# A change to a kernel

A Trainium2 kernel in raw Bass. Each change is traced through the code before it is run; then its result is given, and at the end why.

## The inputs

From the reference program:

~~~python
kernel_name = 'mk_prb_d1_jaxref_r4_38bd3c'
_drawn_inputs = setup_inputs
def setup_inputs(seed: int=0):
    np.random.seed(seed)
    _w = jnp.asarray
    def _L0_attn_setup():
        import jax, jax.numpy as jnp
        import numpy as np
        K_FACTOR = 0.5
        key = jax.random.key(seed)
        k1, k2, k3, k4 = jax.random.split(key, 4)
        B, S, H, I = (1, 512, 1024, 2752)
        x = jax.random.normal(k1, (B, S, H), dtype=jnp.float32)
        w_gate = jax.random.normal(k2, (I, H), dtype=jnp.float32) * 0.02
        w_up = jax.random.normal(k3, (I, H), dtype=jnp.float32) * 0.02
        w_down = jax.random.normal(k4, (H, I), dtype=jnp.float32) * 0.02
        return {'x': x, 'w_gate': w_gate, 'w_up': w_up, 'w_down': w_down}
    _L0_attn_in = _L0_attn_setup()
    def _L0_ffn_setup():
        import jax, jax.numpy as jnp
        import numpy as np
        HID, INT, LAT, NE, K = (1024, 2048, 512, 8, 2)
        LN_EPS = 1e-05
        def _layernorm(x, gamma, beta):
            mu = jnp.mean(x, axis=-1, keepdims=True)
            var = jnp.var(x, axis=-1, keepdims=True)
            return (x - mu) * jax.lax.rsqrt(var + LN_EPS) * gamma + beta
        key = jax.random.key(seed)
        ks = jax.random.split(key, 8)
        s = lambda d: 1.0 / np.sqrt(d)
        return {'hidden_states': jax.random.normal(ks[0], (4, 512, HID), jnp.float32), 'gate_w': jax.random.normal(ks[1], (HID, NE), jnp.float32) * s(HID), 'up_w': jax.random.normal(ks[2], (HID, INT), jnp.float32) * s(HID), 'down_w': jax.random.normal(ks[3], (INT, HID), jnp.float32) * s(INT), 'fc1_w': jax.random.normal(ks[4], (HID, LAT), jnp.float32) * s(HID), 'fc2_w': jax.random.normal(ks[5], (LAT, HID), jnp.float32) * s(LAT), 'expert_w': jax.random.normal(ks[6], (LAT, LAT), jnp.float32), 'ln_gamma': jnp.ones((HID,), jnp.float32), 'ln_beta': jnp.zeros((HID,), jnp.float32)}
    _L0_ffn_in = _L0_ffn_setup()
    _d = {'L0_attn_x': _L0_attn_in['x'], 'L0_attn_w_gate': _L0_attn_in['w_gate'], 'L0_attn_w_up': _L0_attn_in['w_up'], 'L0_attn_w_down': _L0_attn_in['w_down'], 'L0_ffn_gate_w': _L0_ffn_in['gate_w'], 'L0_ffn_up_w': _L0_ffn_in['up_w'], 'L0_ffn_down_w': _L0_ffn_in['down_w'], 'L0_ffn_fc1_w': _L0_ffn_in['fc1_w'], 'L0_ffn_fc2_w': _L0_ffn_in['fc2_w'], 'L0_ffn_expert_w': _L0_ffn_in['expert_w'], 'L0_ffn_ln_gamma': _L0_ffn_in['ln_gamma'], 'L0_ffn_ln_beta': _L0_ffn_in['ln_beta']}
    _x0 = _d['L0_attn_x']
    _d['L0_attn_x'] = jax.random.normal(jax.random.fold_in(jax.random.key(seed), 1), (4, 512, 1024), dtype=_x0.dtype)
    del _x0
    return _d
def setup_inputs(seed=0):
    import zlib
    import numpy as np
    out = dict(_drawn_inputs(seed))
    spreads = {'L0_ffn_ln_gamma': (1.0, 0.2), 'L0_ffn_ln_beta': (0.0, 0.1)}
    factors = {}
    for name, (base, spread) in spreads.items():
        noise = np.random.default_rng([zlib.crc32(name.encode()), seed]).standard_normal(out[name].shape)
        drawn = base * np.exp(spread * noise) if base else spread * noise
        out[name] = jnp.asarray(drawn.astype(out[name].dtype))
    for name, factor in factors.items():
        out[name] = (out[name] * factor).astype(out[name].dtype)
    return out
~~~

## The kernel

This version passes the check below. Parts that the changes do not touch are left out, as marked.

~~~python
from collections import namedtuple
from contextlib import ExitStack
import numpy as np
import concourse.bass as bass
from concourse import mybir
F32 = mybir.dt.float32
F32R = mybir.dt.float32r
I32 = mybir.dt.int32
U8 = mybir.dt.uint8
BF16 = mybir.dt.bfloat16
I16 = mybir.dt.int16
ALU = mybir.AluOpType
ACT = mybir.ActivationFunctionType
AX = mybir.AxisListType
P = 128
N = 512
TOKENS, HID = 2048, 1024
GATED, SHARED, LATENT, EXPERTS = 2752, 2048, 512, 8
KEPT = GATED - GATED // 2
EPS = 1e-5
TILES = N // P
BLOCKS = TOKENS // N
HK = HID // P
HALF = HK // 2
LK = LATENT // P
GK = -(-GATED // P)
LAST = GATED - (GK - 1) * P
PAD = P - LAST
assert PAD == LAST
GC = -(-GATED // N)
TAIL = GATED - (GC - 1) * N
SC = SHARED // N
RING = 6
EXTRA = 4
RAW = 4
LAG = 4
BITS = 31
COUNTS = 6
NEAR = 3
# ... lines 40 to 52 stand in the diff
_tail = (("gate", GC - 1), HK)
_middle = [(("latent", 0), HK), (("hidden", 0), HK), (("hidden", 1), HK),
           (("routed", 0), LK), (("routed", 1), LK), (("shared", 0), HK), (("shared", 1), HK),
# ... lines 56 to 61 stand in the diff
def _first_pair(p):
    found = []
    for n in range(4 * HALF):
# ... lines 65 to 73 stand in the diff
                source = ("mixed", p, k, int(right[1]) - 1)
            else:
                source = (PAIRS[p][int(right[2]) - 1], k + HALF * (int(right[1]) - 1))
            found.append(Granule(("fast", p), HALF * q + k, ("fast", p, q), range(2), k == 0, k == HALF - 1, source))
    return found
def _plain(name, n):
    return [Granule(name, k, name, range(TILES), k == 0, k == n - 1, (name, k)) for k in range(n)]
class Plan:
    def __init__(self, b):
        later = b > 0
        found = _plain(*_tail) if later else []
        for p in range(FAST[b] if later else FIRST_PAIRS):
            found += _fast_pair(p) if later else _first_pair(p)
# ... lines 87 to 99 stand in the diff
        for m, g in enumerate(found):
            self.start.setdefault(g.key, m)
            if g.closes:
# ... lines 103 to 111 stand in the diff
        self.read_up_at = {end[key] + (2 if key[1] in (0, GROUPS[-1]) else LAG): key for key in end if key[0] == "up"}
        if later:
# ... lines 114 to 119 left out
            self.signs_at = {end["fast", p, q] + FAST_LAG + 3: (p, q) for p in range(UP_PAIR) for q in (5, 6)}
# ... lines 121 to 146 stand in the diff
        else:
# ... lines 148 to 150 left out
            self.turned_at.update({out0 + c: [c] for c in range(AHEAD, GK)})
# ... lines 152 to 157 stand in the diff
        self.turn_tokens_at = {out1 + TURN_AFTER[t] + LAG: t for t in range(TILES)}
# ... lines 159 to 163 left out
TURN_LEAD = 5
FIRST_SEARCH = 76
# ... lines 166 to 171 stand in the diff
AT = {bm: g for g, bm in enumerate(STREAM)}
FIRST = [("token", 0), ("token", 1), ("weights", 0), ("token", 2), ("token", 3), ("weights", 1)]
FIRST_AT, _m = {}, 0
# ... lines 175 to 179 left out
def bank_of(b, key):
    if key[0] == "fast":
        _, p, q, j = key
# ... lines 183 to 189 stand in the diff
    return 4 * PLANS[b].sets[key[:2]] + key[2]
def tokens_after(b, m):
    k = m - PLANS[b].out1
    return TURN_AFTER.index(k) if k in TURN_AFTER and b + 1 < BLOCKS else None
FILLED, USE, USED = {}, {}, []
_uses, _used = list(FIRST_USES), 0
for _b, _m in STREAM:
# ... lines 197 to 207 left out
def filled(b, key):
    return FILLED[b, key]
def emptied(b, key):
    bank, use = USE[b, key]
    return bank, 1 + use + 1
def granule_read(eng, granule_used, bank_filled, g):
    b, m = STREAM[g]
    granule = PLANS[b].granules[m]
# ... lines 216 to 219 left out
HIGH_FROM = {"latent": 0, "hidden": LK, "turn": LK + SC * TILES, "token": LK + SC * TILES + GK}
# ... lines 221 to 229 stand in the diff
NS = TILES - NV
# ... lines 231 to 233 left out
assert NEAR == 3
# ... lines 235 to 253 stand in the diff
        _next = (_s + 1) % RING
    SLOT.append(_s)
    BEFORE.append(_last.get(_s))
    _last[_s] = _g
# ... lines 258 to 262 left out
_stores, _last, _raws = [0] * RING, {}, [0] * (2 * RAW)
for _m, _g in enumerate(FIRST_PLAN.granules):
    _stores[SLOT[_m]] += _g.source in LOADED_AGAIN
    STORES.append(_stores[SLOT[_m]])
    _s = _m % (2 * RAW) if _g.step[0] == "pair" else _m % RAW
    RAW_SLOT.append(_s)
    RAW_BEFORE.append(_last.get(_s))
    _last[_s] = _m
# ... lines 271 to 279 left out
OWN_LOADS = {at + i: (n, i) for n, at in OWN_FROM.items() for i in range(4)}
# ... lines 281 to 289 stand in the diff
    _g = PLANS[_b].granules[_m]
# ... lines 291 to 301 left out
# ... lines 302 to 307 stand in the diff
MAG_STEPS = (GC - 1) + 4
SETTLES = 9
def searched(k):
    return 3 if k < 0 else 3 + NV + 2 + k * (NV + SETTLES)
PICKED = searched(COUNTS - 1) + NV + 3
SEARCHES = PICKED + 2 * TILES + 9
def program(nc, x, w_gate, w_up, w_down, up_w, down_w, fc1_w, expert_w, fc2_w, gamma, beta, routed_w, y):
    ctx = ExitStack()
    with ctx:
        def sb(name, shape, dt):
            return ctx.enter_context(nc.sbuf_tensor(name, shape, dt))
        def over(name, shape, dt, offset):
            return nc.alloc_sbuf_tensor_at(name, shape, dt, offset=offset)
        def sem(name):
            return ctx.enter_context(nc.semaphore(name))
        split_w = nc.dram_tensor("split_w", (FIRST_PLAN.count, P, 2, N), F32, kind="Internal").ap()
        mixed_w = nc.dram_tensor("mixed_w", (len(PAIRS) * HALF, 4, P, N), F32, kind="Internal").ap()
# ... lines 325 to 328 left out
        u_at = a_at + size
        rows_at = u_at + size
# ... lines 331 to 333 left out
        acc = over("acc", [P, TILES, HID], F32, acc_at)
# ... lines 335 to 338 left out
        hidden = [over(f"hidden{i}", [P, HK, N], F32R, u_at + i * HK * N * 4) for i in range(2)]
# ... lines 340 to 342 left out
        latent = [first_latent] + [later_latent] * (BLOCKS - 1)
# ... lines 344 to 360 left out
        a11 = [over(f"a11_{j}", [P, HALF, P], F32, signs_at + 4 * j * N) for j in range(2)]
# ... lines 362 to 367 stand in the diff
# ... lines 368 to 406 left out
        banks = [ctx.enter_context(nc.psum_tensor(f"bank{i}", [P, N], F32)) for i in range(8)]
# ... lines 408 to 417 left out
        spilled = [sem(f"spilled{i}") for i in range(4)]
# ... lines 419 to 426 left out
# ... lines 427 to 432 stand in the diff
# ... lines 433 to 435 left out
        bank_filled = sem("bank_filled")
        bank_emptied = [sem(f"bank_emptied{i}") for i in range(8)]
        operand_hi = sem("operand_hi")
# ... lines 439 to 443 left out
        search = sem("search")
        counted = sem("counted")
# ... lines 446 to 453 left out
        masked = sem("masked")
# ... lines 455 to 461 left out
        def words_of(source):
            (kind, i), k = source
            if kind in ("gate", "up"):
                width = N if i < GC - 1 else TAIL + EXPERTS + TAIL
                src = w_gate if kind == "gate" else w_up
                return src[k * P:(k + 1) * P, i * N:i * N + width], width
            if kind == "latent":
                return fc1_w[k * P:(k + 1) * P, :], N
            if kind == "hidden":
                return up_w[k * P:(k + 1) * P, i * N:(i + 1) * N], N
            if kind == "routed":
                return routed_w[k * P:(k + 1) * P, i * N:(i + 1) * N], N
            if kind == "shared":
                k += HK * (i // 2)
                return down_w[k * P:(k + 1) * P, i % 2 * N:(i % 2 + 1) * N], N
            k = CHUNKS[k]
            return w_down[k * P:(k + 1) * P, i * N:(i + 1) * N], N
# ... lines 479 to 503 left out
        def _(sp):
# ... lines 505 to 529 left out
            def load_own_mix(n, i):
# ... lines 531 to 533 left out
                src, width = words_of((PAIRS[p][i // 2], k + i % 2 * HALF))
                sp.dma_start(own[:, i, :], src).then_inc(own_loaded, 16)
# ... lines 536 to 541 stand in the diff
                sp.dma_start(gamma_all[:, :], gamma.to_broadcast([P, HID])).then_inc(consts_loaded, 16)
                sp.dma_start(beta_all[:, :], beta.to_broadcast([P, HID])).then_inc(consts_loaded, 16)
# ... lines 544 to 546 left out
            def load_back(b, c):
                sp.wait_ge(spilled[c], 16 * b)
                sp.dma_start(prod[:, 4 * c:4 * c + 4, :, :], spilled_u[c]).then_inc(up_back[c], 16)
            def load_slot(g):
# ... lines 551 to 563 stand in the diff
                        sp.wait_ge(late_stored, 64 * (n - FIRST_MIXES + 1))
                    sp.dma_start(slot_of(g)[:, 1, :].bitcast(F32), mixed_w[n, MIX_PLACE[i]]).then_inc(slot_loaded[SLOT[g]], 16)
# ... lines 566 to 592 left out
            def other_loads(b, m):
# ... lines 594 to 599 left out
                if b == 0 and m in OWN_LOADS:
# ... lines 601 to 618 stand in the diff
                    if m == plan.out1 + LAG + 2 + t:
# ... lines 620 to 655 left out
        def _(pool):
# ... lines 657 to 670 left out
            def sum_lo(b, i, j):
                columns = slice(j * P, (j + 1) * P)
                pool.wait_ge(summed, 8 * (b - 1) + 4 * j + 4)
                pool.wait_ge(sums_hi, sum_count(b, i, j))
# ... lines 675 to 680 stand in the diff
                pool.wait_ge(late_loaded, 64 * (n - FIRST_MIXES + 1))
                pool.tensor_tensor(b11, b12, b11, ALU.subtract).then_inc(late_mixes, 1)
                pool.tensor_tensor(b12, b22, b12, ALU.subtract).then_inc(late_mixes, 1)
# ... lines 684 to 687 left out
            for b in range(BLOCKS):
                plan = PLANS[b]
                for m in range(plan.count):
# ... lines 691 to 704 left out
                    if b and POOL_LO[g] > POOL_LO[g - 1]:
                        pool.wait_ge(mixed_hi, MIXED[g])
                        pool.tensor_tensor(slot_of(g)[:, 1, :], slot_of(g)[:, 1, :].bitcast(F32), slot_of(g)[:, 0, :],
                                           ALU.subtract).then_inc(pool_lo, 1)
# ... lines 709 to 714 stand in the diff
                        n = i % 2 * TILES + t
                        pool.tensor_tensor(squares[:, n, :], squares[:, n, :], squares[:, n, :],
                                           ALU.mult).then_inc(squared, 1)
# ... lines 718 to 736 left out
        def _(act):
            def split(m):
                width = width_of(FIRST_PLAN.granules[m])
                raw_here(act, m)
                slot_free(act, m)
                act.activation(slot_of(m)[:, 0, 0:width], raw_of(m)[:, 0:width], ACT.Copy).then_inc(hi_ready, 1)
# ... lines 743 to 745 left out
            def count(b, k, n, t):
                act.wait_ge(search, b * SEARCHES + searched(k))
                if b or k >= 0 or n:
                    act.wait_ge(counted, (b * (COUNTS + 1) + k + 1) * NS + n)
                if k < 0:
                    act.activation(junk_s[:, :, :], mag[:, :, t, :], ACT.Copy,
                                   accum_out=cnt[:, t:t + 1]).then_inc(counted, 1)
                else:
                    act.activation(junk_s[:, :, :], mag[:, :, t, :], ACT.Sign, scale=-1.0,
                                   bias=tried[:, 0, t:t + 1], accum_out=cnt[:, t:t + 1]).then_inc(counted, 1)
# ... lines 756 to 774 left out
            def read_fast(b, p, q):
                c, d = (name[1] for name in PAIRS[p])
                for j in range(2):
                    key = ("fast", p, q, j)
                    bank, value = emptied(b, key)
                    if q == 0:
                        act.wait_ge(bank_filled, filled(b, key))
                        act.activation(results_of(PAIRS[p][0])[:, :, j, :],
                                       banks[bank][:, :].rearrange("p (k n) -> p k n", n=P),
                                       ACT.Copy).then_inc(bank_emptied[bank], 1)
                    if q in (2, 4, 5, 6) and PAIRS[p][q in (4, 5)][0] == "gate":
                        chunk, t = {2: (c, j), 4: (d, j), 5: (d, 2 + j), 6: (c, 2 + j)}[q]
# ... lines 787 to 792 stand in the diff
# ... lines 793 to 855 left out
            for b in range(BLOCKS):
                plan = PLANS[b]
                for m in range(plan.count):
# ... lines 859 to 861 left out
                    if plan.granules[m].source[0] == "mixed":
                        act.wait_ge(slot_loaded[SLOT[g]], 16 * LOADS[g])
                        act.activation(slot_of(g)[:, 0, :], slot_of(g)[:, 1, :].bitcast(F32),
                                       ACT.Copy).then_inc(mixed_hi, 1)
# ... lines 866 to 873 stand in the diff
# ... lines 874 to 895 left out
        def _(pe):
# ... lines 897 to 927 left out
            def fast_granule(b, m):
# ... lines 929 to 944 stand in the diff
                        parts = [part[:, row, t * P:(t + 1) * P] for part in tok]
                    last = product(banks[bank_of(b, (*granule.key, j))][:, :], parts, right,
# ... lines 947 to 1031 left out
        def _(dve):
# ... lines 1033 to 1090 left out
            def mix_own(n):
# ... lines 1092 to 1095 left out
                dve.tensor_tensor(b12, b22, b12, ALU.subtract).then_inc(own_mixes, 1)
                dve.wait_ge(own_mixes, at + 1)
# ... lines 1098 to 1103 stand in the diff
                    key = ("fast", p, q, j)
                    bank, value = emptied(b, key)
                    words = banks[bank][:, :].rearrange("p (k n) -> p k n", n=P)
# ... lines 1107 to 1150 left out
            def read_step(b, name):
# ... lines 1152 to 1166 left out
                for t in range(TILES):
# ... lines 1168 to 1170 left out
                    if kind == "latent":
# ... lines 1172 to 1178 stand in the diff
                        dve.scalar_tensor_tensor(out=acc[:, t, cols], in0=banks[bank][:, :], scalar=route[:, t:t + 1],
# ... lines 1180 to 1392 left out
            for b in range(BLOCKS):
                plan = PLANS[b]
                for m in range(plan.count):
# ... lines 1396 to 1400 left out
                    if VECTOR_LOS[g] > (VECTOR_LOS[g - 1] if g else 0):
# ... lines 1402 to 1408 stand in the diff
# ... lines 1409 to 1439 left out
# ... lines 1440 to 1446 stand in the diff
                            inverse(TILES + 8 * b + t, t)
# ... lines 1448 to 1485 left out
~~~

## The check

Each version is built for the chip and then run in the instruction-level simulator with its race detector on. The run must end, and the outputs must be finite and agree with the reference within bounds. A version can fail by a data race, a semaphore race, a deadlock, NaN or inf, wrong values, a read of memory that it has not written, or a refusal by the build. The simulator fills memory that was never written with NaN and refuses most reads of bytes that still belong to an earlier tile.

## Change 1, to the kernel above

~~~diff
--- before.py
+++ after.py
@@ -40,13 +40,20 @@
 AIM = KEPT - 1 - NEAR
 ROUND = 1.5 * 2 ** 23
 PAIRS = [(("gate", 0), ("gate", 1)), (("gate", 2), ("gate", 3)), (("gate", GC - 2), ("up", GC - 2)),
-         (("up", 0), ("up", 1)), (("up", 2), ("up", 3))]
+         (("up", 0), ("up", 1)), (("up", 2), ("up", 3)),
+         (("shared", 0), ("shared", 1)), (("shared", 2), ("shared", 3))]
 FAST = [0, 5, 5, 5]
+WIDE = [False, False, True, True]
+SHARED_PAIRS = [5, 6]
 FIRST_PAIRS = 2
 UP_PAIR, SPILLED = 2, (3, 4)
 PRODUCTS = ["A11 B11", "S2 T2", "A12 B21", "S1 T1", "S4 B22", "S3 T3", "A22 T4"]
+SHARED_PRODUCTS = ["A11 B11", "S3 T3", "A12 B21", "A22 T4", "S1 T1", "S2 T2", "S4 B22"]
+SHARED_TARGETS = {"A11 B11": (11, 12, 21, 22), "S3 T3": (21, 22), "A12 B21": (11,), "A22 T4": (21,),
+                  "S1 T1": (12, 22), "S2 T2": (12, 21, 22), "S4 B22": (12,)}
 PRODUCT_BANK = [[4, 6, 0, 2, 4, 6, 0], [2, 4, 6, 4, 6, 0, 2], [4, 6, 0, 4, 6, 0, 2],
-                [4, 6, 0, 4, 6, 0, 2], [4, 6, 0, 4, 6, 0, 2]]
+                [4, 6, 0, 4, 6, 0, 2], [4, 6, 0, 4, 6, 0, 2],
+                [0, 2, 6, 4, 0, 2, 6], [0, 2, 6, 4, 0, 2, 6]]
 FAST_LAG = 6
 VECTOR_LO = "A22 T4"
 Granule = namedtuple("Granule", "step k key tiles opens closes source")
@@ -56,6 +63,7 @@
            (("hidden", 2), HK), (("hidden", 3), HK)]
 _last = [(("shared", 2), HK), (("shared", 3), HK), *((("up", c), HK) for c in range(GC - 2)), (("out", 0), GK),
          (("out", 1), GK)]
+_WIDE_STEPS = [*_middle[:2], *_middle[3:5], _middle[2], SHARED_PAIRS[0], *_middle[7:9], SHARED_PAIRS[1], *_last[-2:]]
 _later = [*_middle[1:3], _middle[0], *_middle[5:], *_last[:2], *_middle[3:5], *_last[-2:]]
 GROUPS = [GC - 2, GC - 1, *range(GC - 2)]
 CHUNKS = [c for g in GROUPS for c in range(4 * g, min(4 * g + 4, GK))]
@@ -65,9 +73,11 @@
         name, k = PAIRS[p][n % 4 // 2], n // 4 + n % 2 * HALF
         found.append(Granule(("pair", p), n, name, range(TILES), k == 0, n // 4 == HALF - 1 and n % 2 == 1, (name, k)))
     return found
+def products(p):
+    return SHARED_PRODUCTS if p in SHARED_PAIRS else PRODUCTS
 def _fast_pair(p):
     found = []
-    for q, product in enumerate(PRODUCTS):
+    for q, product in enumerate(products(p)):
         right = product.split()[1]
         for k in range(HALF):
             if right[0] == "T":
@@ -87,13 +97,21 @@
         steps = _later
         if not later:
             steps = [_tail, (("gate", GC - 2), HK), *_middle, (("up", GC - 2), HK), *_last]
+        wide = self.wide = WIDE[b]
         for step in steps:
             found += _plain(*step)
-        if later:
+        if wide:
+            found = found[:-sum(n for _, n in steps)]
+            for step in _WIDE_STEPS:
+                found += _fast_pair(step) if step in SHARED_PAIRS else _plain(*step)
+            steps = [step for step in _WIDE_STEPS if step not in SHARED_PAIRS]
+        elif later:
             at = [m for m, g in enumerate(found) if g.step in (("shared", 2), ("shared", 3))]
             found[at[0]:at[-1] + 1] = [found[m] for m in sorted(at, key=lambda m: (found[m].k // HALF, m))]
         self.sets = {_tail[0]: 0, **{("gate", c): c % 2 for c in range(2 * FIRST_PAIRS)}}
         self.sets.update({name: s % 2 for s, (name, n) in enumerate(steps, 1 if later else 0)})
+        if wide:
+            assert [self.sets[name] for name, n in steps] == [1, 0, 1, 0, 1, 0, 1, 0, 1]
         self.granules = found
         self.count = len(found)
         self.start, self.end = {}, {}
@@ -103,9 +121,12 @@
                 self.end[g.key] = m
         self.out0, self.out1 = (self.start[key] for key in (("out", 0), ("out", 1)))
         end, out0, out1 = self.end, self.out0, self.out1
-        ups = end[("shared", 3)] + 1
+        self.units_at, self.early_sum_at, self.units_hi_at, self.early_hi_at = {}, {}, {}, {}
+        self.late_hi_at, self.units_lo_at, self.units_cut_at = {}, {}, {}
+        shared_end = end["fast", SHARED_PAIRS[1], 6] if wide else end[("shared", 3)]
+        ups = shared_end + 1
         self.read_at = {end[key] + LAG: key for key in end if key[0] in ("gate", "latent", "routed", "shared")}
-        if later:
+        if later and not wide:
             for i in range(2):
                 del self.read_at[end["routed", i] + LAG]
                 self.read_at[end["routed", i] + 2] = ("routed", i)
@@ -121,26 +142,57 @@
             self.signs_at[end["fast", UP_PAIR, 6] + FAST_LAG + 3] = (UP_PAIR, 6)
             first, second = (end["fast", p, 6] for p in SPILLED)
             self.up_signs_at = {first + FAST_LAG + 2: 0, first + FAST_LAG + 4: 1, second + 4: 2, second + 5: 3}
+            if wide:
+                for p in SHARED_PAIRS:
+                    done = end["fast", p, 6]
+                    self.fast_at.update({end["fast", p, q] + FAST_LAG: (p, q) for q in range(5)})
+                    self.fast_at.update({done: (p, 5), done + 1: (p, 6)})
+                for n, p in enumerate(SHARED_PAIRS):
+                    even, odd = (end[("hidden", 2 * n + i)] for i in range(2))
+                    begun = self.start[("hidden", 2 * n + 1)]
+                    self.units_cut_at.update({even + 2: (n, 0), odd + 8: (n, 1)})
+                    self.units_at.update({even + 2: (n, 0), odd + 1: (n, 1)})
+                    self.early_sum_at[begun + 2] = n
+                    self.units_hi_at.update({begun + 3: (n, 0), odd + 8: (n, 1)})
+                    self.early_hi_at[begun + 4] = n
+                    self.late_hi_at[odd + 9] = n
+                    self.units_lo_at.update({begun + 5: (n, "early"), odd + 8: (n, "A12"), odd + 10: (n, "A22"),
+                                             odd + 12: (n, "S1"), odd + 15: (n, "S2"), odd + 19: (n, "S4")})
+            self.norm_load = shared_end + 1 if wide else last + 12
             self.spill_at = {first + FAST_LAG + 3: 0, first + FAST_LAG + 5: 1, second + 6: 2, second + 7: 3}
         first = last + 7 if later else FIRST_SEARCH
         steps_at = [first + (4 if later else 8) * k for k in range(COUNTS + 2)]
+        if wide:
+            steps_at = [last + 6 + 7 * k // 2 for k in range(COUNTS + 2)]
+            first = steps_at[0]
         self.mean_at = self.search_from = first
         self.search_at = {m: k for k, m in enumerate(steps_at[1:COUNTS + 1])}
-        self.search_end = steps_at[COUNTS + 1] + 3 * TILES + 1
-        self.pick_at = {steps_at[COUNTS + 1] + 3 * t: t for t in range(TILES)}
-        self.pick_from = steps_at[COUNTS + 1]
+        self.pick_from = self.start[("hidden", 2)] + 1 if wide else steps_at[COUNTS + 1]
+        self.search_end = self.pick_from + (2 if wide else 3) * TILES + 1
+        self.pick_at = {self.pick_from + (2 if wide else 3) * t: t for t in range(TILES)}
         self.count_at = {first: -1, **self.search_at}
         order = [GC - 1, 1, 0, 3, 2, 4] if later else [0, 1, 2, 3, GC - 1, 4]
         self.signs_before = {c: i + (i > order.index(GC - 1)) for i, c in enumerate(order)}
-        self.back_at = end[("shared", 3)] if later else None
-        read = {("up", c): self.back_at + 4 + 3 * c for c in range(4)} if later else {}
+        self.back_at = {}
+        if wide:
+            self.back_at = {end["fast", SHARED_PAIRS[1], 3]: [0], shared_end: [1], out0 + 1: [2], out0 + 3: [3]}
+            read = {("up", c): out0 + at - 1 for c, at in enumerate((-1, 3, 6, 9))}
+        elif later:
+            self.back_at = {shared_end: range(4)}
+            read = {("up", c): shared_end + 4 + 3 * c for c in range(4)}
+        else:
+            read = {}
         read.update({key: end[key] + LAG for key in end})
         self.mask_at = {max(self.search_end + 1 + i, read.get(("up", g), 0) + 1): g
                         for i, g in enumerate(GROUPS[:-1])}
-        self.mask_at[out0 + 5 if later else out0 + 3] = GROUPS[-1]
+        self.mask_at[out0 + 9 if wide else out0 + 5 if later else out0 + 3] = GROUPS[-1]
         self.gated_at = {out0 - TURN_LEAD + c: c for c in range(GK)}
+        if wide:
+            for c in range(6):
+                del self.gated_at[out0 - TURN_LEAD + c]
+            self.gated_at.update({self.search_end + 3 + c: c for c in range(6)})
         if later:
-            self.turns_after = {out0 + at: turns for at, turns in LATER_TURNS.items()}
+            self.turns_after = {out0 + at: turns for at, turns in (WIDE_TURNS if wide else LATER_TURNS).items()}
             self.turned_at = {m + 2: turns for m, turns in self.turns_after.items()}
             self.turns_after.update({out0 + i - 4: [i] for i in range(LATER_AHEAD, GK)})
             self.turned_at.update({out0 + i: [i] for i in range(LATER_AHEAD, GK)})
@@ -152,6 +204,8 @@
         assert len(self.mask_at) == GC
         self.read_hidden_at = {end[("hidden", i)] + LAG: ("hidden", i) for i in range(SC)}
         self.hidden_at = {end[("hidden", i)] + LAG + 1 + (1 if later and i > 1 else 2) * t: (i, t) for i in range(SC) for t in range(TILES)}
+        if wide:
+            self.read_hidden_at, self.hidden_at = {}, {}
         self.norm_at = [out0 + 6 + (3 if later else 5) * t for t in range(TILES)]
         self.tokens_at = [out0 + 20, out0 + 21] if later else [out1 + 2, out1 + 4]
         self.tokens_at += [out1 + 10, out1 + 14]
@@ -166,6 +220,8 @@
 LATER_TURNS = {-3: [0], -2: [1], 0: [2, 3], 1: [4, 5]}
 LATER_AHEAD = 6
 LATER_TURN_BANK = [0, 3, 4, 5, 6, 7]
+WIDE_TURNS = {-6: [0], -4: [1], -1: [2], 0: [3], 1: [4, 5]}
+WIDE_TURN_BANK = [4, 5, 4, 5, 6, 7]
 PLANS = [Plan(b) for b in range(BLOCKS)]
 FIRST_PLAN = PLANS[0]
 STREAM = [(b, m) for b in range(BLOCKS) for m in range(PLANS[b].count)]
@@ -183,7 +239,7 @@
         return PRODUCT_BANK[p][q] + j
     if key[0] == "turn":
         if b:
-            return LATER_TURN_BANK[key[1]] if key[1] < LATER_AHEAD else 4 + (key[1] - 2) % 4
+            return (WIDE_TURN_BANK if WIDE[b] else LATER_TURN_BANK)[key[1]] if key[1] < LATER_AHEAD else 4 + (key[1] - 2) % 4
         return key[1] if key[1] < AHEAD else 4 + key[1] % 4
     if key[0] == "token":
         return 2 * (key[1] % 2) + key[2]
@@ -221,9 +277,9 @@
 LATENT_AFTER = 2 * TILES
 HIGHS = LK + SC * TILES + GK + 2 * TILES
 def highs(b, kind, n):
-    if b and kind == "latent":
+    if b and not WIDE[b] and kind == "latent":
         n += LATENT_AFTER
-    if b and kind == "hidden" and n <= LATENT_AFTER:
+    if b and not WIDE[b] and kind == "hidden" and n <= LATENT_AFTER:
         n -= LK
     return 2 * TILES + b * HIGHS + HIGH_FROM[kind] + n
 NV = TILES // 2
@@ -235,19 +291,21 @@
 SQUARE_LAG = 2
 COUNT_LAG = 1
 _scalar = [("gate", c) for c in range(GC)] + [("latent", 0)] + [("hidden", i) for i in range(SC)]
-SCALAR_READS = [_scalar + [(kind, i) for i in range(2)] for kind in ["routed"] + ["shared"] * (BLOCKS - 1)]
+SCALAR_READS = [_scalar + [(kind, i) for i in range(2)] for kind in ("shared" if b and not wide else "routed" for b, wide in enumerate(WIDE))]
 GPSIMD_HI = []
 def scalar_his(m):
     return sum(1 for x in range(m + 1) if x not in GPSIMD_HI)
-SLOT, BEFORE, LOADS = [], [], []
+SLOT, BEFORE, LOADS, PHASE = [], [], [], {}
 _last, _loads, _next = {}, [0] * (RING + EXTRA), 0
 for _g, (_b, _m) in enumerate(STREAM):
     _fast = PLANS[_b].granules[_m].step[0] == "fast"
-    if _fast and PLANS[_b].start["fast", 0, 0] == _m:
+    _phase = [_p for _p in (0, *SHARED_PAIRS) if PLANS[_b].start.get(("fast", _p, 0)) == _m]
+    if _phase:
+        _from, PHASE[_b, _phase[0]] = _m, _m
         _order = [(_next + i) % RING for i in range(RING)] + list(range(RING, RING + EXTRA))
         _last.update({_s: _g - 1 for _s in range(RING, RING + EXTRA)})
     if _fast:
-        _s = _order[(_m - PLANS[_b].start["fast", 0, 0]) % (RING + EXTRA)]
+        _s = _order[(_m - _from) % (RING + EXTRA)]
     else:
         _s = _next
     if _s < RING:
@@ -281,9 +339,15 @@
 OWN_AT = {at + 5: n for n, at in OWN_FROM.items()}
 OWN_STORES = {at + 6: n for n, at in OWN_FROM.items()}
 FIRST_NORM_LOAD = 158
+SHARED_SETS = range(SHARED_PAIRS[0] * HALF, (SHARED_PAIRS[1] + 1) * HALF)
+SHARED_FROM = {n: 158 + 7 * i for i, n in enumerate(SHARED_SETS)}
+SHARED_LOADS = {at + i: (n, i) for n, at in SHARED_FROM.items() for i in range(4)}
+SHARED_AT = {at + 5: n for n, at in SHARED_FROM.items()}
+SHARED_STORES = {at + 6: n for n, at in SHARED_FROM.items()}
 MIX_PLACE = [0, 3, 2, 1]
 def vector_makes(granule):
-    return PRODUCTS[granule.key[2]] == VECTOR_LO and granule.key[1] < SPILLED[0]
+    _, p, q = granule.key
+    return products(p)[q] == VECTOR_LO and (p < SPILLED[0] or p in SHARED_PAIRS)
 MIXED, POOL_LO, VECTOR_LOS = [], [], []
 _pool, _vector = 0, 0
 for _b, _m in STREAM:
@@ -302,6 +366,16 @@
 def sum_count(b, i, j):
     return len(SUM_ORDER) * (b - 1) + SUM_ORDER.index((i, j)) + 1
 FAST_SILUS = 4 * (GC - 1)
+UNIT_SLOT = {"A11": (0, 1), "A12": (2, 3), "A22": (4, 5), "S1": (6, 7)}
+SUM_SLOT = {"S3": (0, 1), "S2": (3, 2), "S4": (4, 5)}
+EARLY_RAW = 2
+UNIT_SUMS = 1 + 2 * HALF + 1
+UNIT_HIS = 4
+UNIT_LOS = ["A11", "S3", *(("A12", k) for k in range(HALF)), "A22", "S1", "S2", "S4"]
+def shared_round(b, n):
+    return 2 * WIDE[:b].count(True) + n
+def unit_lo(b, n, what):
+    return len(UNIT_LOS) * shared_round(b, n) + UNIT_LOS.index(what) + 1
 SIGNED = [(b, g) for b in range(1, BLOCKS) for g in (GC - 2, 0, 1, 2, 3)]
 def pair_of(g):
     return next((p, side) for p, pair in enumerate(PAIRS) for side, name in enumerate(pair) if name == ("up", g))
@@ -362,6 +436,16 @@
         a12 = [over(f"a12_{j}", [P, HALF, P], F32, signs_at + 8 * N + 4 * j * N) for j in range(2)]
         a22 = over("a22", [P, HALF, P], F32, signs_at + 16 * N)
         assert 20 * N <= GK * TILES * P
+        unit_raw = over("unit_raw", [P, 8, HALF, 2 * P], F32, u_at)
+        unit_r = over("unit_r", [P, 8, HALF, 2 * P], F32R, u_at)
+        unit_sums = over("unit_sums", [P, 6, HALF, 2 * P], F32, rows_at)
+        unit_sums_r = over("unit_sums_r", [P, 6, HALF, 2 * P], F32R, rows_at)
+        assert 6 * HALF * 2 * P * 4 <= 2 * HID * 4 + RAW * N * 4 + GK * TILES * P
+        shared_own = over("shared_own", [P, 4, N], F32, rows_at)
+        def unit_parts(name):
+            if name in SUM_SLOT:
+                return [unit_sums_r[:, i, :, :] for i in SUM_SLOT[name]]
+            return [unit_r[:, i, :, :] for i in UNIT_SLOT[name]]
         ident = sb("ident", [P, P], F32)
         gamma_all = sb("gamma_all", [P, HID], F32)
         more_at = nc.sbuf_base - HID * 4
@@ -427,6 +511,14 @@
         sums_lo = sem("sums_lo")
         fast_silu = sem("fast_silu")
         up_signed = sem("up_signed")
+        units_cut = sem("units_cut")
+        units_made = sem("units_made")
+        unit_summed = sem("unit_summed")
+        unit_sum_hi = sem("unit_sum_hi")
+        units_lo = sem("units_lo")
+        shared_loaded = sem("shared_loaded")
+        shared_mixes = sem("shared_mixes")
+        shared_stored = sem("shared_stored")
         rows_loaded = [sem(f"rows_loaded{i}") for i in range(2)]
         consts_loaded = sem("consts_loaded")
         ident_ready = sem("ident_ready")
@@ -536,6 +628,17 @@
             def store_own_mix(n):
                 sp.wait_ge(own_mixes, 4 * (n - OWN_SETS[0]) + 4)
                 sp.dma_start(mixed_w[n].rearrange("i p n -> p i n"), own[:, :, :]).then_inc(own_stored, 16)
+            def load_shared_mix(n, i):
+                p, k = n // HALF, n % HALF
+                if n > SHARED_SETS[0]:
+                    sp.wait_ge(shared_stored, 16 * (n - SHARED_SETS[0]))
+                else:
+                    sp.wait_ge(bank_filled, filled(1, ("fast", FAST[1] - 1, len(PRODUCTS) - 1, 1)))
+                src, width = words_of((PAIRS[p][i // 2], k + i % 2 * HALF))
+                sp.dma_start(shared_own[:, i, :], src).then_inc(shared_loaded, 16)
+            def store_shared_mix(n):
+                sp.wait_ge(shared_mixes, 4 * (n - SHARED_SETS[0]) + 4)
+                sp.dma_start(mixed_w[n].rearrange("i p n -> p i n"), shared_own[:, :, :]).then_inc(shared_stored, 16)
             def load_norm(b):
                 if b == 0:
                     sp.wait_ge(own_stored, 16 * len(OWN_SETS))
@@ -551,13 +654,22 @@
                 b, m = STREAM[g]
                 granule = PLANS[b].granules[m]
                 slot_free(sp, g)
-                if SLOT[g] >= RING and m < PLANS[b].start["fast", 0, 0] + RING + EXTRA:
+                if SLOT[g] >= RING and m < PHASE[b, 0] + RING + EXTRA:
                     sp.wait_ge(apply_step, b * 4 * TILES)
+                for n, p in enumerate(SHARED_PAIRS):
+                    if WIDE[b] and SLOT[g] >= RING and m in range(PHASE[b, p], PHASE[b, p] + RING + EXTRA):
+                        if n == 0:
+                            sp.wait_ge(search, b * SEARCHES + searched(COUNTS - 1) + NV)
+                            sp.wait_ge(counted, (b + 1) * (COUNTS + 1) * NS)
+                        else:
+                            sp.wait_ge(masked, (b * GC + 1) * TILES)
                 if granule.source[0] == "mixed":
                     _, p, k, i = granule.source
                     n = p * HALF + k
                     if n < FIRST_MIXES:
                         sp.wait_ge(mixes_stored[n % 2], 16 * (n // 2 + 1))
+                    elif n in SHARED_SETS:
+                        sp.wait_ge(shared_stored, 16 * (n - SHARED_SETS[0] + 1))
                     elif n in OWN_SETS:
                         sp.wait_ge(own_stored, 16 * (n - OWN_SETS[0] + 1))
                     else:
@@ -601,18 +713,24 @@
                     load_own_mix(*OWN_LOADS[m])
                 if b == 0 and m in OWN_STORES:
                     store_own_mix(OWN_STORES[m])
-                if m == (plan.fast_end + 12 if b else FIRST_NORM_LOAD):
+                if b == 1 and m in SHARED_LOADS:
+                    load_shared_mix(*SHARED_LOADS[m])
+                if b == 1 and m in SHARED_STORES:
+                    store_shared_mix(SHARED_STORES[m])
+                if m == (plan.norm_load if b else FIRST_NORM_LOAD):
                     load_norm(b)
                 if b:
                     if m in plan.spill_at:
                         spill(b, plan.spill_at[m])
-                    if m == plan.back_at:
-                        for c in range(4):
-                            load_back(b, c)
+                    for c in plan.back_at.get(m, []):
+                        load_back(b, c)
                 for t in range(TILES):
                     if m == plan.residual_load[t]:
                         if t < 2:
-                            sp.wait_ge(bank_filled, filled(b, ("shared", 3, TILES - 1) if b else ("routed", 1, TILES - 1)))
+                            final = ("fast", SHARED_PAIRS[1], 6, 1) if WIDE[b] else ("shared", 3, TILES - 1)
+                            sp.wait_ge(bank_filled, filled(b, final if b else ("routed", 1, TILES - 1)))
+                            if b == 1:
+                                sp.wait_ge(shared_stored, 16 * len(SHARED_SETS))
                         else:
                             sp.wait_ge(apply_step, b * 4 * TILES + 4 * (t - 1))
                         load_rows(b, t)
@@ -675,6 +793,39 @@
                 whole = sums_raw[i][:, :, columns] if i < 3 else {3: a11, 4: a12}[i][j][:, :, :]
                 pool.tensor_tensor(sums[i][1][:, :, columns], whole, sums[i][0][:, :, columns],
                                    ALU.subtract).then_inc(sums_lo, 1)
+            def lower_units(b, n, what):
+                at = shared_round(b, n)
+                if what == "early":
+                    hi, lo = UNIT_SLOT["A11"]
+                    pool.wait_ge(unit_summed, at * UNIT_SUMS + 1)
+                    pool.wait_ge(operand_hi, highs(b, "hidden", (2 * n + 1) * TILES))
+                    pool.tensor_tensor(unit_r[:, lo, :, :], unit_raw[:, lo, :, :], unit_r[:, hi, :, :],
+                                       ALU.subtract).then_inc(units_lo, 1)
+                    hi, lo = SUM_SLOT["S3"]
+                    pool.wait_ge(unit_sum_hi, at * UNIT_HIS + 1)
+                    pool.tensor_tensor(unit_sums_r[:, lo, :, :], unit_sums[:, EARLY_RAW, :, :], unit_sums_r[:, hi, :, :],
+                                       ALU.subtract).then_inc(units_lo, 1)
+                elif what == "A12":
+                    hi, lo = UNIT_SLOT[what]
+                    for k in range(HALF):
+                        pool.wait_ge(unit_summed, at * UNIT_SUMS + 1 + 2 * k + 2)
+                        pool.wait_ge(operand_hi, highs(b, "hidden", (2 * n + 1) * TILES + k + 1))
+                        pool.tensor_tensor(unit_r[:, lo, k, :], unit_raw[:, lo, k, :], unit_r[:, hi, k, :],
+                                           ALU.subtract).then_inc(units_lo, 1)
+                elif what in UNIT_SLOT:
+                    hi, lo = UNIT_SLOT[what]
+                    pool.wait_ge(unit_summed, (at + 1) * UNIT_SUMS)
+                    if what == "S1":
+                        pool.wait_ge(unit_sum_hi, at * UNIT_HIS + 4)
+                    else:
+                        pool.wait_ge(operand_hi, highs(b, "hidden", (2 * n + 2) * TILES))
+                    pool.tensor_tensor(unit_r[:, lo, :, :], unit_raw[:, lo, :, :], unit_r[:, hi, :, :],
+                                       ALU.subtract).then_inc(units_lo, 1)
+                else:
+                    hi, lo = SUM_SLOT[what]
+                    pool.wait_ge(unit_sum_hi, at * UNIT_HIS + {"S2": 2, "S4": 3}[what])
+                    pool.tensor_tensor(unit_sums_r[:, lo, :, :], unit_sums[:, lo, :, :], unit_sums_r[:, hi, :, :],
+                                       ALU.subtract).then_inc(units_lo, 1)
             def late_mix(n):
                 b11, b21, b12, b22 = (late_place(n, i) for i in range(4))
                 at = 4 * (n - FIRST_MIXES)
@@ -709,6 +860,8 @@
                     if m in SUMS_LO_AT[b]:
                         for j in range(2):
                             sum_lo(b, SUMS_LO_AT[b][m], j)
+                    if m in plan.units_lo_at:
+                        lower_units(b, *plan.units_lo_at[m])
                     if m - SQUARE_LAG in plan.hidden_at:
                         i, t = plan.hidden_at[m - SQUARE_LAG]
                         pool.wait_ge(operand_hi, highs(b, "hidden", i * TILES + t + 1))
@@ -787,6 +940,34 @@
                         words = mag[:, 4 * chunk:4 * chunk + 4, t, :]
                         act.wait_ge(bank_emptied[bank], value)
                         act.activation(words, words, ACT.Silu).then_inc(fast_silu, 1)
+            def cut_units(b, n, odd):
+                if n == 0 and not odd:
+                    for c in range(4):
+                        act.wait_ge(spilled[c], 16 * b)
+                for k in range(HALF):
+                    words = banks[bank_of(b, ("hidden", 2 * n + odd, k))][:, :].rearrange("p (h n) -> p h n", h=2)
+                    act.wait_ge(bank_filled, filled(b, ("hidden", 2 * n + odd, k)))
+                    act.activation(unit_raw[:, 3:6:2, k, :] if odd else unit_raw[:, 1:8:6, k, :], words,
+                                   ACT.Relu).then_inc(units_cut, 1)
+            def upper_units(b, n, odd):
+                for k in range(HALF):
+                    act.wait_ge(units_made, shared_round(b, n) * 2 * HALF + odd * HALF + k + 1)
+                    hi, words = ((unit_r[:, 2:5:2, k, :], unit_raw[:, 3:6:2, k, :]) if odd else
+                                 (unit_r[:, 0, k, :], unit_raw[:, 1, k, :]))
+                    act.activation(hi, words, ACT.Copy).then_inc(operand_hi, 1)
+            def upper_early_sum(b, n):
+                act.wait_ge(unit_summed, shared_round(b, n) * UNIT_SUMS + 1)
+                act.activation(unit_sums_r[:, SUM_SLOT["S3"][0], :, :], unit_sums[:, EARLY_RAW, :, :],
+                               ACT.Copy).then_inc(unit_sum_hi, 1)
+            def upper_late_sums(b, n):
+                at = shared_round(b, n) * UNIT_SUMS
+                act.wait_ge(unit_summed, at + UNIT_SUMS - 1)
+                for name in ("S2", "S4"):
+                    hi, lo = SUM_SLOT[name]
+                    act.activation(unit_sums_r[:, hi, :, :], unit_sums[:, lo, :, :], ACT.Copy).then_inc(unit_sum_hi, 1)
+                hi, lo = UNIT_SLOT["S1"]
+                act.wait_ge(unit_summed, at + UNIT_SUMS)
+                act.activation(unit_r[:, hi, :, :], unit_raw[:, lo, :, :], ACT.Copy).then_inc(unit_sum_hi, 1)
             def read_step(b, name):
                 kind, i = name
                 if kind == "latent" and b == 0:
@@ -866,8 +1047,16 @@
                     if m in SUMS_HI_AT[b]:
                         for j in range(2):
                             sum_hi(b, SUMS_HI_AT[b][m], j)
-                    if b and m in plan.fast_at:
+                    if b and m in plan.fast_at and plan.fast_at[m][0] not in SHARED_PAIRS:
                         read_fast(b, *plan.fast_at[m])
+                    if m in plan.units_cut_at:
+                        cut_units(b, *plan.units_cut_at[m])
+                    if m in plan.units_hi_at:
+                        upper_units(b, *plan.units_hi_at[m])
+                    if m in plan.early_hi_at:
+                        upper_early_sum(b, plan.early_hi_at[m])
+                    if m in plan.late_hi_at:
+                        upper_late_sums(b, plan.late_hi_at[m])
                     for at in (plan.read_at, plan.read_hidden_at):
                         if m in at and at[m] in SCALAR_READS[b]:
                             read_step(b, at[m])
@@ -929,16 +1118,22 @@
                 granule = PLANS[b].granules[m]
                 _, p, q = granule.key
                 k = granule.k % HALF
-                left = PRODUCTS[q].split()[0]
+                left = products(p)[q].split()[0]
                 weights_here(b, m)
-                if granule.opens and left[0] == "S":
+                if p in SHARED_PAIRS:
+                    n = SHARED_PAIRS.index(p)
+                    if granule.opens or left == "A12":
+                        pe.wait_ge(units_lo, unit_lo(b, n, (left, k) if left == "A12" else left))
+                elif granule.opens and left[0] == "S":
                     pe.wait_ge(sums_lo, sum_count(b, int(left[1]), 1))
                 right = [slot_of(AT[b, m])[:, part, :] for part in range(2)]
                 for j in range(2):
                     if granule.opens:
                         wait_bank(b, (*granule.key, j))
                     columns = slice(j * P, (j + 1) * P)
-                    if left[0] == "S":
+                    if p in SHARED_PAIRS:
+                        parts = [part[:, k, columns] for part in unit_parts(left)]
+                    elif left[0] == "S":
                         parts = [part[:, k, columns] for part in sums[int(left[1])]]
                     else:
                         t, row = j + 2 * (int(left[1]) - 1), k + HALF * (int(left[2]) - 1)
@@ -1098,6 +1293,60 @@
                 dve.tensor_tensor(b22, b22, b11, ALU.subtract).then_inc(own_mixes, 1)
                 dve.wait_ge(own_mixes, at + 3)
                 dve.tensor_tensor(b21, b21, b22, ALU.subtract).then_inc(own_mixes, 1)
+            def mix_shared(n):
+                b11, b21, b12, b22 = (shared_own[:, i, :] for i in range(4))
+                at = 4 * (n - SHARED_SETS[0])
+                dve.wait_ge(shared_loaded, 64 * (n - SHARED_SETS[0] + 1))
+                dve.tensor_tensor(b11, b12, b11, ALU.subtract).then_inc(shared_mixes, 1)
+                dve.tensor_tensor(b12, b22, b12, ALU.subtract).then_inc(shared_mixes, 1)
+                dve.wait_ge(shared_mixes, at + 1)
+                dve.tensor_tensor(b22, b22, b11, ALU.subtract).then_inc(shared_mixes, 1)
+                dve.wait_ge(shared_mixes, at + 3)
+                dve.tensor_tensor(b21, b21, b22, ALU.subtract).then_inc(shared_mixes, 1)
+            def make_units(b, n, odd):
+                at = shared_round(b, n)
+                for k in range(HALF):
+                    bank = bank_of(b, ("hidden", 2 * n + odd, k))
+                    words = banks[bank][:, :].rearrange("p (h n) -> p h n", h=2)
+                    out = unit_raw[:, 3:6:2, k, :] if odd else unit_raw[:, 1:8:6, k, :]
+                    dve.wait_ge(units_cut, at * 2 * HALF + odd * HALF + k + 1)
+                    dve.scalar_tensor_tensor(out=out, in0=words, scalar=0.0, in1=out, op0=ALU.max,
+                                             op1=ALU.mult).then_inc(bank_emptied[bank], 1)
+                    value = emptied(b, ("hidden", 2 * n + odd, k))[1]
+                    dve.wait_ge(bank_emptied[bank], value)
+                    dve.sem_inc(units_made, 1)
+                if not odd:
+                    return
+                a12, a22, s3 = unit_raw[:, 3, :, :], unit_raw[:, 5, :, :], unit_sums[:, EARLY_RAW, :, :]
+                s4 = unit_sums[:, SUM_SLOT["S4"][1], :, :]
+                dve.wait_ge(units_lo, unit_lo(b, n, "S3"))
+                for k in range(HALF):
+                    dve.tensor_tensor(s3[:, k, :], a22[:, k, :], s3[:, k, :], ALU.subtract).then_inc(unit_summed, 1)
+                    dve.wait_ge(unit_summed, at * UNIT_SUMS + 1 + 2 * k + 1)
+                    dve.tensor_tensor(s4[:, k, :], a12[:, k, :], s3[:, k, :], ALU.subtract).then_inc(unit_summed, 1)
+                dve.tensor_tensor(unit_raw[:, 7, :, :], unit_raw[:, 7, :, :], a22, ALU.add).then_inc(unit_summed, 1)
+            def early_sum(b, n):
+                if n == 0:
+                    dve.wait_ge(bank_filled, filled(b, ("routed", 1, TILES - 1)))
+                dve.tensor_tensor(unit_sums[:, EARLY_RAW, :, :], unit_raw[:, 1, :, :], unit_raw[:, 7, :, :],
+                                  ALU.subtract).then_inc(unit_summed, 1)
+            def read_shared(b, p, q):
+                for j in range(2):
+                    bank, value = emptied(b, ("fast", p, q, j))
+                    dve.wait_ge(bank_filled, filled(b, ("fast", p, q, j)))
+                    if q or p > SHARED_PAIRS[0]:
+                        added = ("fast", p, q - 1, j) if q else ("fast", p - 1, 6, j)
+                        added_bank, added_value = emptied(b, added)
+                        dve.wait_ge(bank_emptied[added_bank], added_value)
+                    targets = SHARED_TARGETS[SHARED_PRODUCTS[q]]
+                    for target in targets:
+                        t, i = j + 2 * (target // 20), target % 10 - 1
+                        if p == SHARED_PAIRS[0] and q == 0:
+                            other, other_value = emptied(b, ("routed", i, t))
+                            dve.wait_ge(bank_emptied[other], other_value)
+                        words = acc[:, t, i * N:(i + 1) * N]
+                        ins = dve.tensor_tensor(words, banks[bank][:, :], words, ALU.add)
+                    ins.then_inc(bank_emptied[bank], 1)
             def read_fast(b, p, q):
                 left, right = (results_of(name) for name in PAIRS[p])
                 for j in range(2):
@@ -1172,7 +1421,7 @@
                         dve.wait_ge(operand_hi, highs(b, kind, t + 1))
                         dve.tensor_tensor(latent[b][1][:, t, :], banks[bank][:, :], latent[b][0][:, t, :],
                                           ALU.subtract).then_inc(bank_emptied[bank], 1)
-                    if kind == "routed" and b:
+                    if kind == "routed" and b and not WIDE[b]:
                         dve.wait_ge(bank_filled, filled(b, key))
                         over_bank, over_value = emptied(b, ("shared", 2 + i, t))
                         dve.wait_ge(bank_emptied[over_bank], over_value)
@@ -1402,7 +1651,15 @@
                         dve.wait_ge(mixed_hi, MIXED[g])
                         dve.tensor_tensor(slot_of(g)[:, 1, :], slot_of(g)[:, 1, :].bitcast(F32), slot_of(g)[:, 0, :],
                                           ALU.subtract).then_inc(vector_lo, 1)
-                    if b and m in plan.fast_at and plan.fast_at[m][1]:
+                    if b == 1 and m in SHARED_AT:
+                        mix_shared(SHARED_AT[m])
+                    if m in plan.units_at:
+                        make_units(b, *plan.units_at[m])
+                    if m in plan.early_sum_at:
+                        early_sum(b, plan.early_sum_at[m])
+                    if b and m in plan.fast_at and plan.fast_at[m][0] in SHARED_PAIRS:
+                        read_shared(b, *plan.fast_at[m])
+                    elif b and m in plan.fast_at and plan.fast_at[m][1]:
                         read_fast(b, *plan.fast_at[m])
                     if b and m in plan.signs_at:
                         p, q = plan.signs_at[m]
@@ -1440,7 +1697,8 @@
                     for t in range(TILES):
                         if m == plan.norm_at[t]:
                             for i in range(2):
-                                bank, value = emptied(b, ("routed", i, t) if b else ("shared", 2 + i, t))
+                                key = ("fast", SHARED_PAIRS[1], 5 + i, t % 2) if WIDE[b] else ("routed", i, t)
+                                bank, value = emptied(b, key if b else ("shared", 2 + i, t))
                                 dve.wait_ge(bank_emptied[bank], value)
                             moments(TILES + 8 * b + t, t, acc[:, t, :])
                         if m == plan.norm_at[t] + 1:
~~~

### Trace

1. Hunks in order.
- Constants: pairs 5 and 6 (shared), `WIDE`, `SHARED_PRODUCTS`, targets and banks.
- Plan: wide step order, unit schedules, search, pick, mask, gate, turn and load-back times.
- Turn banks, `highs`, `SCALAR_READS`, slot phases.
- Shared mix schedule (block 1, m from 158), `unit_lo` counters.
- Overlays `unit_raw`/`unit_r` (at `u_at`), `unit_sums` and `shared_own` (at `rows_at`). Eight semaphores.
- SP: shared mix loads and stores, extra-slot waits, residual wait.
- Pool `lower_units`; ACT `cut_units`, `upper_*`; PE operands; DVE `mix_shared`, `make_units`, `early_sum`, `read_shared`, norm wait.

2. Algebra. Is the product form right? `mix_shared` leaves i=0: T1=B12-B11, i=2: T3=B22-B12, i=3: T2=B22-T1, i=1: B21-T2, a negated T4. `MIX_PLACE` [0,3,2,1] sends T1,T2,T3,T4 to places 0,3,2,1, which matches. Left side: raw slots 1,7 hold A11,A21 and slots 3,5 hold A12,A22. S3=A11-A21, S2=A22-S3, S4=A12-S2, S1=A21+A22. Targets: C11=P1+A12B21; C21=P1+S2T2+S3T3+A22T4'; C22=P1+S2T2+S3T3+S1T1; C12=P1+S2T2+S1T1+S4B22. `SHARED_TARGETS` says exactly that. Target 21 with j=1 gives t=3, i=0, so tokens and columns are right.

3. Wide order: latent, hidden0, routed0, routed1, hidden1, pair 5, hidden2, hidden3, pair 6, out0, out1. Sets 1,0,1,0,1,0,1,0,1. Pair 5 q0 takes banks 0,1 after routed1; q2 takes 6,7 and q3 takes 4,5 after hidden1; q4 reuses 0,1 after `read_shared(5,0)`, scheduled at odd+10 and needed at odd+17. No cycle there.

4. Semaphore arithmetic. `unit_summed` per round: 1 early, 8 in the loop, 1 for S1, which is `UNIT_SUMS` = 10. The loop waits for `at*10+1+2k+1` before S4 reads S2[k]. `unit_sum_hi`: S3, S2, S4, S1 = 4. `units_lo`: A11, S3, four A12, A22, S1, S2, S4 = 10, issued by Pool at begun+5, odd+8, +10, +12, +15, +19, the same order as `UNIT_LOS`. `operand_hi`: four per hidden step, 16 per block, matching `SC * TILES`; latent comes first in wide blocks, and `highs` drops the reordering there.

5. Could Pool overwrite a raw word still wanted? A11's lo replaces raw slot 1, read by `early_sum`; Pool waits `at*UNIT_SUMS+1`. A12[k] is read by S4[k]; Pool waits `+2k+2`. A22 and S1 wait for the full round. S3's raw slot 2 is overwritten with S2 only after `dve.wait_ge(units_lo, unit_lo(b, n, "S3"))`, which follows Pool's read, and Pool followed ACT's read through `unit_sum_hi`. Each is guarded.

6. `make_units`: ACT applies Relu into unit_raw; DVE waits `units_cut`, then multiplies max(bank,0) by it in place. One PSUM input, so the operand limit holds. `dve.sem_inc(units_made, 1)` is a sequencer increment, and the Trainium skill's PSUM page says such an increment alone is no completion signal. Here `dve.wait_ge(bank_emptied[bank], value)` precedes it, and that count comes from the multiply itself.

7. Deadlock at odd? DVE waits at odd+1 for a cut ACT issues at odd+8. Before then ACT prepares mixed granules of S3 T3 (odd+5..odd+8). PE can run A11 and S3 on early operands, made at begun+3..begun+5. Ten slots cover those loads without needing A12. The extra slots wait for search and counts, whose last step is at last+27, before pair 5 starts at last+33. In pair 6 they wait for the first mask, at hidden2 start+11; pair 6 starts at +16, so hidden2 and hidden3 are already queued. ACT's exact lookahead is in lines left out.

8. Second round overwrites. ACT writes slots 1,7 for hidden2 only after `bank_filled` of hidden2, which PE fills after pair 5. `early_sum` for n=1 reuses sum slot 2 after that same chain. Round one waits all four `spilled[c]` at 16*b and routed's last fill. Unit bytes are 8*4*256*4 = 32768, exactly 16 chunks of 2048 if prod lies at `u_at`; those are the spilled chunks. Its placement is left out.

9. Load-back: c=0 at the end of pair 6's fourth product, after A11 and A12; c=1 at pair 6's end; c=2,3 after out0 begins. If prod lies there, chunks 0..3 cover slots 0,1, chunks 4..7 cover 2,3, and so on, each dead by then. Whether SP's position implies PE completion is in lines left out.

10. `read_shared` chain. p=5,q=0 waits each routed bank's emptying; every later q waits the previous product's `bank_emptied` for the same j. Only the last target's add carries the increment; the Trainium skill's tensor and PSUM pages give VectorE as strict FIFO, so the last completion covers earlier adds. Reads at done and done+1 keep order. Norm waits products 5 and 6 for j=t%2, covering all targets.

11. Shared mixes, block 1: sets 20..27, m 158..213, fitting 28 sets in `mixed_w`. First load waits pair 4's last fill; each next set waits the previous store; the mix waits 64 per set; slots wait `16 * (n - 19)`. Residual loads in block 1 wait all eight stores. Could `shared_own` hit block 1's latent, live until routed? The old residual load wrote row buffers after shared 3, without a wait for routed's end; with that passing, latent sits elsewhere than the 8192 row bytes.

12. Masks: group reads out0-2, +2, +5, +8; masks search_end+1, +2, out0-1, +3, +6, +9, six distinct keys. Gating of chunks 0..5 covers groups 4 and 5 after their masks; chunk 18 gates at out0+13. Turns: banks 4,5 reused after reads at out0-4 and out0-2; banks 6,7 follow q6, read at out0. Bank 4's q3 is read at out0-7, before turn 0 at out0-6.

13. Search spacing becomes 3 or 4 granules; the settling schedule is left out, so nothing is concluded. New space is overlay only: 24576 ≤ 27648 at `rows_at`.

14. No failure follows from the printed lines. The riskiest access is reuse of unit slots by in-place lo writes and by round two; `pool.wait_ge(unit_summed, ...)` and ACT's `bank_filled` wait close it. Remaining risk lies in hidden aliases and the tighter search. The forecast is a pass.

Verdict before the run: it passes the check (chance of passing: 69 in 100).

### Result

The version passed the check. It also gave the right result on a Trainium2 chip.

## Why change 1 passed

A near version failed with a data race:

~~~text
RaceCondition: Single-core race (core 0)
READ(acc_49) without proper synchronization with prior op WRITE(acc_49) which is DVE instruction #1017, but this READ is only synchronized with DVE instructions through #1014.
Prior Instruction I-22199 : DVE TensorTensor wait:S[bank_emptied6]>=53 out=[dt.float32@acc_49_set+2048:[[4096, 128], [1, 512]]] in=[dt.float32@bank0_set:[[512, 128], [1, 512]], dt.float32@acc_49_set+2048:[[4096, 128], [1, 512]]] op=AluOpType.add 
[cut]
~~~

From that version to this one:

~~~diff
--- before.py
+++ after.py
@@ -1335,4 +1335,8 @@
                     bank, value = emptied(b, ("fast", p, q, j))
                     dve.wait_ge(bank_filled, filled(b, ("fast", p, q, j)))
+                    if q or p > SHARED_PAIRS[0]:
+                        added = ("fast", p, q - 1, j) if q else ("fast", p - 1, 6, j)
+                        added_bank, added_value = emptied(b, added)
+                        dve.wait_ge(bank_emptied[added_bank], added_value)
                     targets = SHARED_TARGETS[SHARED_PRODUCTS[q]]
                     for target in targets:
~~~

The weakest place is `read_shared`: every product does a read, add and write-back on `words = acc[:, t, i * N:(i + 1) * N]`, and several successive products share targets ("A11 B11" and "S3 T3", for example). The lines that hold it build `added` from product `q - 1`, or from product 6 of the earlier pair, and then run `dve.wait_ge(bank_emptied[added_bank], added_value)`.

The near version lacks only those lines. Its prior write is an add from bank 0 that waits on `bank_emptied6`. That fits pair 5, `q == 0`, `j == 0`, target 21: `PRODUCT_BANK` gives bank 0, and `routed` 0 at t=2 sits in bank 4+2=6. The offset 2048 is t=2, i=0. The reader is likely the next product, "S3 T3", whose targets are (21, 22); the message is cut before it names it. The read is synchronized only through #1014, the write is #1017.

The rule: a read of bytes just written on the same VectorE queue needs a wait or an explicit drain. The message shows it for the checker. The Trainium skill's VectorE page reports stale same-engine reads between two consecutive operations measured on trn2, and that one operation in between removed them. With the wait, product 0's last add, which carries the increment, must finish before product 1 reads. The near version's behaviour on a chip: not run.

The trace in hindsight. The forecast was right. Step 10 decided it: it saw that each later product waits for the previous product's `bank_emptied` at the same j, which is exactly what the near version lacked. In step 10, "the last completion covers earlier adds" is an inference: the pages give VectorE a FIFO queue, and state in-order completion only for matmuls. The pass bears it out for the checker. Steps 7, 8, 9, 11 and 13 leaned on left-out lines: ACT's lookahead, where `prod` and latent lie, SP's position, and the search settling. The pass settles those doubts for the simulator, and the chip run gave the right result.

To carry over. When a change accumulates several VectorE products in place into the same SBUF words, check that each product waits on a completion count of the previous one, across the boundary between pairs too; queue order alone does not protect the read.
